# A change to a kernel

A Trainium2 kernel in raw Bass. Each change is traced through the code before it is run; then its result is given, and at the end why.

## The inputs

From the reference program:

~~~python
kernel_name = 'mk_gnn_resnorm_d1_gnn_r32_950bf6'
~~~

The reference program's inputs, by name, type and shape:

~~~text
x: float32 [50000, 128]
src: int32 [50000]
dst: int32 [50000]
edge_attr_3: float32 [50000, 3]
edge_weight: float32 [50000]
L0_gnn_W_up0: float32 [32, 32]
L0_gnn_W_up1: float32 [32, 32]
L0_gnn_mlp_w0: float32 [8, 64]
L0_gnn_mlp_b0: float32 [64]
L0_gnn_mlp_w1: float32 [64, 64]
L0_gnn_mlp_b1: float32 [64]
L0_gnn_mlp_w2: float32 [64, 128]
L0_gnn_mlp_b2: float32 [128]
L0_gnn_W_out0: float32 [64, 32]
L0_gnn_W_out1: float32 [64, 32]
~~~

## The kernel

This version passes the check below. Parts that the changes do not touch are left out, as marked.

~~~python
from contextlib import ExitStack
import concourse.bass as bass
from concourse import mybir
from concourse.alu_op_type import AluOpType as ALU
F32 = mybir.dt.float32
I32 = mybir.dt.int32
ACT = mybir.ActivationFunctionType
AX_X = mybir.AxisListType.X
P = 128
N = 50000
E = 50000
D = 128
MUL = 32
NB = 8
HID = 64
AVG = 16.0
EPS = 1e-5
G = 4
ROWE = G * P
UNITS = -(-E // ROWE)
FULL = E // ROWE
TILES = UNITS * G
PAIRS = UNITS // 2
LAG = 6
RING = 4
SRING = 8
STATS_AFTER = 4
NORM_AFTER = STATS_AFTER + 1
RATE = 3 / 4
FAR = 100.0
DENSE_FROM = 4
SPARE = (G + 1) * P
MIDW = 9 * MUL
ROWS = 13
CHUNK = P * ROWS
CHUNKS = N // CHUNK
REST = N - CHUNKS * CHUNK
PIECE = 625
PIECES = N // PIECE
PIECES_FIRST = 2
ROUNDS = 3
SSTEPS = 5 + 3 * ROUNDS
RSQRT_BITS = float(0x5f3759df)
assert UNITS % 2 == 0 and LAG <= SRING and (UNITS - 2) % SRING == 0 and UNITS <= P and FULL == UNITS - 1 and FULL >= 96
assert NORM_AFTER > STATS_AFTER and NORM_AFTER > RING // 2 and (UNITS - 2) % RING == 0 and CHUNKS % 2 == 0 and PIECES % 2 == 0 and N % PIECE == 0 and REST <= P
def bass_gnn(nc, x, src, dst, edge_vec, edge_len, W_up0, W_up1, w0, b0, w1, b1, w2, b2, W_out0, W_out1, out):
    acc = nc.dram_tensor("acc", (N + SPARE, D), F32, kind="Internal").ap()
    ctx = ExitStack()
    with ctx:
        def sb(name, shape, dt=F32):
            return ctx.enter_context(nc.sbuf_tensor(name, shape, dt))
        def psum(name, shape):
            return ctx.enter_context(nc.psum_tensor(name, shape, F32))
        def sem(name):
            return ctx.enter_context(nc.semaphore(name))
        ident = sb("ident", [P, P])
        backward = sb("backward", [P, P])
        earlier = sb("earlier", [P, P])
        dump_row = sb("dump_row", [P, G], I32)
        dump_rowf = sb("dump_rowf", [P, G])
        zeros = sb("zeros", [P, SPARE // P, D])
        minus_k = sb("minus_k", [P, NB])
        up_raw = sb("up_raw", [P, D])
        up = sb("up", [P, D])
        mlp0_raw = sb("mlp0_raw", [G * NB, 2, 2 * HID])
        mlp0 = sb("mlp0", [G * NB, 2, 2 * HID])
        mlp1 = sb("mlp1", [2 * HID, 2 * HID])
        mlp2 = sb("mlp2", [2 * HID, 2, D])
        start = sb("start", [HID, 2])
        bias0 = sb("bias0", [2 * HID, 1])
# ... lines 71 to 75 left out
        dst_raw = sb("dst_raw", [UNITS, G, P], I32)
        src_rawf = sb("src_rawf", [UNITS, G, P])
        dst_rawf = sb("dst_rawf", [UNITS, G, P])
        len_raw = sb("len_raw", [UNITS, G, P])
        vec_raw = sb("vec_raw", [UNITS, G, P, 3])
        low_raw = sb("low_raw", [UNITS, G])
        high_raw = sb("high_raw", [UNITS, G])
        low = sb("low", [1, UNITS, G])
        high = sb("high", [1, UNITS, G])
        meet = sb("meet", [1, UNITS, G * (G - 1) // 2])
        meet_too = sb("meet_too", [1, UNITS, G * (G - 1) // 2])
        piece_int = sb("piece_int", [1, UNITS], I32)
        pieces = sb("pieces", [1, UNITS])
        meet_unit = sb("meet_unit", [1, UNITS])
        by_index = sb("by_index", [1, PAIRS])
        scatter_orders = sb("scatter_orders", [1, UNITS], I32)
        least = [sb(f"least{k}", [1, 2 * P]) for k in range(2)]
        final_int = sb("final_int", [1, PAIRS], I32)
        rising = sb("rising", [1, PAIRS])
        final = sb("final", [1, 1 + PAIRS])
# ... lines 96 to 101 left out
        index = sb("index", [P, UNITS, 2, G], I32)
        vec_all = sb("vec_all", [P, TILES, 3])
        vec_sq = sb("vec_sq", [P, TILES, 3])
        norm = sb("norm", [P, TILES])
        len_all = sb("len_all", [P, TILES])
        beyond = sb("beyond", [P, TILES])
        len_clip = sb("len_clip", [P, TILES])
        basis_all = sb("basis_all", [P, TILES, NB])
        sender = sb("sender", [P, SRING, G, D])
        basis = sb("basis", [P, 2, G * NB])
# ... lines 112 to 124 left out
        sumT = sb("sumT", [P, 2, G, 2, P])
        msg = sb("msg", [P, RING, G, D])
        total = sb("total", [P, 4, ROWS, D])
        normed = sb("normed", [P, 2, ROWS, D])
# ... lines 129 to 154 left out
        acc_init = [sem(f"acc_init{b}") for b in range(2)]
        spare_rows = sem("spare_rows")
        table_step = sem("table_step")
        scatter_tables = sem("scatter_tables")
        tables = sem("tables")
        dve_pre = sem("dve_pre")
        act_pre = sem("act_pre")
        dump_ready = sem("dump_ready")
        prepared = sem("prepared")
        directions_ready = sem("directions_ready")
        weights = sem("weights")
        zeroed = sem("zeroed")
        index_in = sem("index_in")
        pool_passed = sem("pool_passed")
        sp_passed = sem("sp_passed")
        gathered = [sem(f"gathered{b}") for b in range(2)]
        basis_staged = sem("basis_staged")
        basisT_ps = sem("basisT_ps")
        senderT_ps = sem("senderT_ps")
        dst_ps = sem("dst_ps")
        basisT_ready = sem("basisT_ready")
        senderT_ready = sem("senderT_ready")
        hid0_ps = sem("hid0_ps")
        hid0_ready = sem("hid0_ready")
        hid1_ps = sem("hid1_ps")
# ... lines 180 to 186 left out
        rowf_ready = sem("rowf_ready")
        dve_step = sem("dve_step")
        dve_step_dot = sem("dve_step_dot")
        wts_ready = sem("wts_ready")
        mid_ready = sem("mid_ready")
        sum_ps = [sem(f"sum_ps{r}") for r in range(2)]
        sum_ready = [sem(f"sum_ready{r}") for r in range(2)]
        msg_ps = sem("msg_ps")
        msg_ready = sem("msg_ready")
        scattered = [[sem(f"scattered{b}_{i}") for i in range(G)] for b in range(2)]
        total_in = [sem(f"total_in{b}") for b in range(2)]
        stat_step = sem("stat_step")
        shift_ready = sem("shift_ready")
        stats_ready = sem("stats_ready")
        normed_ready = sem("normed_ready")
        stored = [sem(f"stored{b}") for b in range(2)]
        block = ctx.enter_context(nc.Block())
        WEIGHT_DMAS = 1 + 3 + G + 2 + 2 + 4 + 1 + 4
        def load_edges(engine, arrays):
            for to, v, w in arrays:
                flat = v if w == 1 else v.rearrange("e c -> (e c)")
                rows = to[:, :, :].rearrange("r q p -> r (q p)") if w == 1 else to[:, :, :, :].rearrange("r q p c -> r (q p c)")
                engine.dma_start(rows[0:96, :], flat[0:96 * ROWE * w].rearrange("(r e) -> r e", r=96)
                                 ).then_inc(edges_in, 16)
            engine.wait_ge(cleared, 4)
            for to, v, w in arrays:
                flat = v if w == 1 else v.rearrange("e c -> (e c)")
                rows = to[:, :, :].rearrange("r q p -> r (q p)") if w == 1 else to[:, :, :, :].rearrange("r q p c -> r (q p c)")
                for r0, r1 in ((96, FULL), (FULL, UNITS)):
                    n = (min(E, r1 * ROWE) - r0 * ROWE) * w
                    engine.dma_start(rows[r0:r1, 0:n // (r1 - r0)],
                                     flat[r0 * ROWE * w:r0 * ROWE * w + n].rearrange("(r e) -> r e", r=r1 - r0)
                                     ).then_inc(edges_in, 16)
        def column(v):
            return v.rearrange("(k a) -> k a", a=1)
        def wide(a, axis, n):
            a = a.unsqueeze(axis)
            shape = list(a.shape)
            shape[axis] = n
            return a.broadcast_to(shape)
        def turns(a, w):
            return a.rearrange("p (j w) (q r) -> p w q j r", w=2, r=2)[:, w]
        def row_tiles(a, w):
            return a[:, w:w + 3:2, 0:UNITS].rearrange("p q (j r) -> p q j r", r=2)
        @block.sync
        def _(sp):
            load_edges(sp, [(dst_raw, dst, 1), (vec_raw, edge_vec, 3)])
            sp.wait_ge(zeroed, 1)
            sp.dma_start(acc[N:N + SPARE, :].rearrange("(p k) d -> p k d", p=P), zeros[:, :, :]).then_inc(spare_rows, 16)
            def copy(h, b, waits=True):
                if waits:
                    sp.wait_ge(acc_init[b], 16 * h)
                    sp.sem_inc(sp_passed, 1)
                rows = bass.ds(N - PIECE - (2 * h + b) * PIECE, PIECE)
                to, of = (a[rows, :].rearrange("n d -> (n d)").rearrange("(p f) -> p f", p=P) for a in (acc, x))
                sp.dma_start(to, of).then_inc(acc_init[b], 16)
            for k in range(PIECES_FIRST):
                copy(k // 2, k % 2, waits=k >= 2)
# ... lines 245 to 259 left out
            for h in range(2):
                for k in range(2):
                    w = W_out0 if h == 0 and k == 0 else W_out1
                    sp.dma_start(out_raw[2 * MUL * k:2 * MUL * (k + 1), h, MUL * k:MUL * (k + 1)], w
                                 ).then_inc(loaded, 16)
# ... lines 265 to 270 left out
            def load(h, b):
                c = 2 * h + b
                sp.wait_ge(stats_ready, c + 1)
                sp.wait_ge(normed_ready, c + 1)
                sp.dma_start(total[:, bass.ds(2 * (h % 2) + b, 1), :, :].rearrange("p b r d -> p (b r d)"),
                             acc[bass.ds(N - CHUNK - c * CHUNK, CHUNK), :].rearrange("(p r) d -> p (r d)", p=P)
                             ).then_inc(total_in[b], 16)
            def landed(j):
                for i in range(G):
                    sp.wait_ge(scattered[1][i], 16 * j + 16)
            def store(h, b):
                c = 2 * h + b
                sp.wait_ge(normed_ready, c + 5)
                sp.sem_inc(sp_passed, 1)
                sp.dma_start(out[bass.ds(N - CHUNK - c * CHUNK, CHUNK), :].rearrange("(p r) d -> p (r d)", p=P),
                             normed[:, b, :, :].rearrange("p r d -> p (r d)")).then_inc(stored[b], 16)
            def orders_of(at):
                order = sp.value_load(dense_orders[0:1, bass.ds(at, 1)], min_val=0, max_val=2 * CHUNKS - 2)
                return [(order // 4, b, (order // 2 if b else order) % 2) for b in range(2)]
            def pair(j, stores=True):
                if stores:
                    for h, b, now in orders_of(j + 1):
                        with sp.If(now):
                            store(h, b)
                for h, b, now in orders_of(j + NORM_AFTER):
                    with sp.If(now):
                        landed(j)
                        load(h, b)
            with sp.Fori(0, PAIRS - 1) as j:
                pair(j)
            pair(PAIRS - 1, stores=False)
            landed(PAIRS - 1)
            done = sp.value_load(done_count[0:1, 0:1], min_val=0, max_val=CHUNKS - 1)
            with sp.If(done % 2):
# ... lines 305 to 310 left out
            sp.wait_ge(normed_ready, CHUNKS + 1)
            sp.dma_start(total[0:REST, CHUNKS % 4, 0, :], acc[0:REST, :]).then_inc(total_in[0], 16)
            for b in range(2):
                sp.wait_ge(stored[b], 16 * (CHUNKS // 2 + 2 - b))
        @block.gpsimd
        def _(pool):
# ... lines 317 to 324 left out
            pool.memset(out_raw[:, :, :], 0.0).then_inc(consts, 1)
            for k in range(NB):
                pool.memset(minus_k[:, k:k + 1], float(-k))
            pool.memset(ident[:, :], 0.0)
            pool.memset(backward[:, :], 0.0)
            pool.iota(by_index[:, :], [[1, PAIRS]], base=0, channel_multiplier=0,
                      allow_small_or_imprecise_dtypes=True)
            pool.memset(final[:, :], 0.0)
            pool.memset(dense_orders[:, :], 0)
            for a in least:
                pool.memset(a[:, :], float(N))
            pool.memset(earlier[:, :], 1.0).then_inc(consts, 1)
            pool.wait_ge(consts, 2)
            pool.affine_select(out=ident[:, :], in_=ident[:, :], compare_op=ALU.not_equal, fill=1.0,
                               base=0, pattern=[[-1, P]], channel_multiplier=1).then_inc(consts, 1)
            pool.affine_select(out=backward[:, :], in_=backward[:, :], compare_op=ALU.not_equal, fill=1.0,
                               base=1 - UNITS, pattern=[[1, P]], channel_multiplier=1).then_inc(consts, 1)
            pool.affine_select(out=earlier[:, :], in_=earlier[:, :], compare_op=ALU.is_gt, fill=0.0,
                               base=0, pattern=[[-1, P]], channel_multiplier=1).then_inc(consts, 1)
            def gathers(u):
                if u >= 2:
                    pool.wait_ge(gathered[u % 2], 16 * G * (u // 2))
                if u >= SRING:
                    pool.wait_ge(senderT_ps, u - SRING + 1)
                for i in range(G):
                    pool.indirect_dma_start(sender[:, u % SRING, i, :], None, x,
                                            bass.IndirectOffsetOnAxis(ap=index[:, u, 0, i:i + 1], axis=0)
                                            ).then_inc(gathered[u % 2], 16)
            def scatters(v):
                c = v % 2
                order = pool.value_load(scatter_orders[0:1, v:v + 1], min_val=2, max_val=2 * PIECES - 1)
                pool.wait_ge(acc_init[0], 16 * (order // 4) + 16)
                pool.wait_ge(acc_init[1], 16 * ((order + 2) // 4))
                meets = order % 2
                pool.wait_ge(rows_ready, v + 1)
                pool.wait_ge(msg_ready, v + 1)
                if v >= 1:
                    for i in range(G):
                        pool.wait_ge(scattered[1 - c][i], 16 * ((v + 1) // 2))
                for i in range(G):
                    if i >= 1:
                        if v >= 2:
                            pool.wait_ge(scattered[c][i - 1], 16 * (v // 2) + 16 * meets)
                        else:
                            pool.wait_ge(scattered[c][i - 1], 16)
                    pool.sem_inc(pool_passed, 1)
                    pool.indirect_dma_start(acc, bass.IndirectOffsetOnAxis(ap=index[:, v, 1, i:i + 1], axis=0),
                                            msg[:, v % RING, i, :], None, compute_op=ALU.add
                                            ).then_inc(scattered[c][i], 16)
            pool.wait_ge(index_in, 1)
            for u in range(LAG):
                gathers(u)
            pool.wait_ge(spare_rows, 16)
            pool.wait_ge(scatter_tables, 1)
            for v in range(UNITS):
                if v + LAG < UNITS:
                    gathers(v + LAG)
                scatters(v)
        @block.tensor
        def _(pe):
            pe.wait_ge(consts, 5)
            pe.wait_ge(edges_f32, 1)
            pe.wait_ge(edges_in, 16 * 12)
            for a, to in ((src_rawf, ps_src), (dst_rawf, ps_dst), (len_raw, ps_len)):
                for q in range(G):
                    mm = pe.transpose(to[:, q, 0:UNITS], a[:, q, :], backward[0:UNITS, 0:UNITS])
                mm.then_inc(planes, 1)
            for c, to in enumerate(ps_vec):
                for q in range(G):
                    mm = pe.transpose(to[:, q, 0:UNITS], vec_raw[:, q, :, c], backward[0:UNITS, 0:UNITS])
                mm.then_inc(planes, 1)
            pe.wait_ge(tile_ends, 2)
            for a, to in ((low_raw, ps_low), (high_raw, ps_high)):
                for q in range(G):
                    mm = pe.transpose(to[0:1, q, 0:UNITS], a[:, q:q + 1], backward[0:UNITS, 0:UNITS])
                mm.then_inc(ends_ps, 1)
            pe.wait_ge(weights, 6)
# ... lines 402 to 405 left out
            def turn(u, k):
                b = k % 2
                pe.wait_ge(basis_staged, u + 1)
                if k >= 1:
                    pe.wait_ge(hid1_ready, u)
                pe.transpose(ps_hid[0:G * NB, 2, :], basis[:, b, :], ident[:, :]).then_inc(basisT_ps, 1)
                if k >= 1:
                    pe.wait_ge(same_ready, u)
                for i in range(G):
                    mm = pe.transpose(ps_dst[:, i, :], dst_now[:, b, i:i + 1].broadcast_to([P, P]), ident[:, :])
                mm.then_inc(dst_ps, 1)
                pe.wait_ge(gathered[b], u * (16 * G // 2) + 16 * G - 16 * G * b // 2)
                if k >= 1:
                    pe.wait_ge(senderT_ready, u)
                for i in range(G):
                    mm = pe.transpose(ps_sT[:, P * i:P * (i + 1)], sender[:, k % SRING, i, :], ident[:, :])
                mm.then_inc(senderT_ps, 1)
            def hidden0(u, k):
                b = k % 2
                pe.wait_ge(basisT_ready, u + 1)
                for q in range(2):
                    mm = pe.matmul(ps_hid[:, q, :], mlp0[:, q, :], basisT[:, b, :], start=True, stop=True)
                mm.then_inc(hid0_ps, 1)
            def hidden1(u, k):
                pe.wait_ge(hid0_ready, u + 1)
                pe.matmul(ps_hid[:, 2:4, :], mlp1[:, :], hid0[:, k % 2, :], start=True, stop=True
                          ).then_inc(hid1_ps, 1)
            def project_up(u, k):
                b = k % 2
                pe.wait_ge(senderT_ready, u + 1)
                if k >= 1:
                    pe.wait_ge(up_used, u)
                for i in range(G):
                    mm = pe.matmul(ps_up[:, i, :], senderT[:, b, P * i:P * (i + 1)], up[:, :], start=True, stop=True)
                mm.then_inc(up_ps, 1)
            def radial(u, k):
                b = k % 2
                pe.wait_ge(hid1_ready, u + 1)
                for i in range(G):
                    mm = pe.matmul(ps_wts[:, i, :], hid1[:, b, P * (i // 2):P * (i // 2 + 1)], mlp2[:, i % 2, :],
                                   start=True, stop=True)
                mm.then_inc(wts_ps, 1)
            def sums(v, k, r):
                b = k % 2
                if r == 0:
                    pe.wait_ge(mid_ready, v + 1)
                if k >= 1:
                    pe.wait_ge(sum_ready[r], v)
                for i in range(2):
                    for h in range(2):
                        mm = pe.matmul(ps_sum[r][:, i, h, :], mid[:, b, 2 * r + i, P * h:P * (h + 1)],
                                       same[:, b, 2 * r + i, :], start=True, stop=True)
                mm.then_inc(sum_ps[r], 1)
            def project_out(v, k):
                b = k % 2
                if k >= 1:
                    pe.wait_ge(msg_ready, v)
                for i in range(G):
                    if i % 2 == 0:
                        pe.wait_ge(sum_ready[i // 2], v + 1)
                    for h in range(2):
                        mm = pe.matmul(ps_msg[:, i, 2 * MUL * h:2 * MUL * (h + 1)], sumT[:, b, i, h, :],
                                       outw[:, h, :], start=True, stop=True)
                mm.then_inc(msg_ps, 1)
# ... lines 470 to 490 left out
                    unit(SRING * j + k, SRING + k)
            unit(UNITS - 2, UNITS - 2)
            unit(UNITS - 1, UNITS - 1, following=False)
            unit(UNITS, UNITS, tail=True)
        @block.scalar
        def _(act):
            load_edges(act, [(src_raw, src, 1), (len_raw, edge_len, 1)])
            for b in range(2):
                act.dma_start(start[:, b:b + 1], column(b0)).then_inc(stored[b], 16)
            len_units = len_all[:, :].rearrange("p (v i) -> p v i", i=G)
            vec_units = vec_all[:, :, :].rearrange("p (v i) c -> p v i c", i=G)
            for k, (a, to) in enumerate([(ps_len, len_units)] + [(ps_vec[c], vec_units[:, :, :, c]) for c in range(3)]):
                act.wait_ge(planes, 3 + k)
                for w in range(2):
                    mm = act.copy(turns(to, w), row_tiles(a, w))
                mm.then_inc(act_planes, 1)
            act.wait_ge(dve_pre, 3)
            for k in range(NB):
                mm = act.activation(basis_all[:, :, k], len_clip[:, :], ACT.Square, scale=float(NB - 1),
# ... lines 510 to 519 left out
            for k in range(4):
                for h in range(2):
                    rows = slice(MUL * k, MUL * (k + 1))
                    y = 3 ** 0.5 if k == 2 or (k == 0 and h == 1) else 1.0
                    mm = act.mul(outw[rows, h, :], out_raw[rows, h, :], by * y)
                mm.then_inc(weights, 1)
            def stage(u, k):
                b = k % 2
                act.copy(basis[:, b, :].rearrange("p (i k) -> p i k", k=NB), basis_all[:, bass.ds(u * G, G), :])
                act.copy(dst_now[:, b, :], dst_all[:, bass.ds(u, 1), :].rearrange("p v i -> p (v i)")
                         ).then_inc(basis_staged, 1)
            def sums_out(v, k, r):
                b = k % 2
                act.wait_ge(sum_ps[r], v + 1)
                act.copy(sumT[:, b, 2 * r:2 * r + 2, :, :], ps_sum[r][:, :, :, :]).then_inc(sum_ready[r], 1)
            def msg_out(v, k):
                b = k % 2
                act.wait_ge(msg_ps, v + 1)
                slot = bass.ds(v % RING, 1)
                if k >= RING:
                    for i in range(G):
                        act.wait_ge(scattered[b][i], 8 * (v - b) - 8 * RING + 16)
                act.copy(msg[:, slot, :, 0:MUL].rearrange("p s i k -> p (s i) k"), ps_msg[:, :, 0:MUL])
                act.copy(msg[:, slot, :, MUL:D].rearrange("p s i (k c) -> p (s i) c k", c=3),
                         ps_msg[:, :, MUL:D].rearrange("p i (c k) -> p i c k", c=3)).then_inc(msg_ready, 1)
            def turned(u, k, stage_next=True):
                b = k % 2
                act.wait_ge(basisT_ps, u + 1)
                act.copy(basisT[:, b, :], ps_hid[0:G * NB, 2, :]).then_inc(basisT_ready, 1)
                act.wait_ge(senderT_ps, u + 1)
                act.copy(senderT[:, b, :], ps_sT[:, :]).then_inc(senderT_ready, 1)
                if stage_next:
                    stage(u + 2, k)
            def silu0(u, k):
                act.wait_ge(hid0_ps, u + 1)
                act.activation(hid0[:, k % 2, :], ps_hid[:, 0:2, :].rearrange("p q e -> p (q e)"), ACT.Silu,
                               bias=bias0[:, :]).then_inc(hid0_ready, 1)
# ... lines 557 to 578 left out
            def normalise(h, b, part, rows=ROWS, parts=P, store=False):
                c = 2 * h + b
                if part == 0:
                    act.wait_ge(shift_ready, c + 1)
                    act.wait_ge(stored[b], 16 * h + 16)
                quarter = bass.ds(2 * (h % 2) + b, 1)
                half = (rows + 1) // 2
                for r in (range(half, rows) if part else range(half)):
                    mm = act.activation(normed[0:parts, b, r, :],
                                        total[0:parts, quarter, r, :].rearrange("p b d -> p (b d)"), ACT.Identity,
                                        scale=rstd[0:parts, b, r:r + 1], bias=shift[0:parts, b, r:r + 1])
                if part == 0 and rows > 1:
                    return
                mm.then_inc(normed_ready, 1)
                if not store:
                    return
                act.wait_ge(normed_ready, c + 5)
                if parts == P:
                    to = out[bass.ds(N - CHUNK - c * CHUNK, CHUNK), :].rearrange("(p r) d -> p (r d)", p=P)
                    act.dma_start(to, normed[:, b, :, :].rearrange("p r d -> p (r d)")).then_inc(stored[b], 16)
                else:
                    act.dma_start(out[0:parts, :], normed[0:parts, b, 0, :]).then_inc(stored[b], 16)
            def pair(j, k):
                order = act.value_load(dense_orders[0:1, bass.ds(j, 1)], min_val=0, max_val=2 * CHUNKS - 2)
                for part in range(2):
                    def dense():
                        for b in range(2):
                            with act.If((order // 2 if b else order) % 2):
                                normalise(order // 4, b, part)
                    unit(2 * j + part, k + part, meanwhile=dense)
            stage(0, 0)
            stage(1, 1)
            turned(0, 0)
            first = RING // 2 + 1
            for u in range(2 * first):
                unit(u, u)
# ... lines 615 to 623 left out
                    normalise(done // 2, 1, part, store=True)
            with act.If(CHUNKS - 1 - done):
                with act.Fori((done + 1) // 2, CHUNKS // 2) as h:
                    for b in range(2):
                        for part in range(2):
                            normalise(h, b, part, store=True)
            normalise(CHUNKS // 2, 0, 0, 1, REST, store=True)
        @block.vector
        def _(dve):
            dve.memset(zeros[:, :, :], 0.0).then_inc(zeroed, 1)
            dve.wait_ge(edges_in, 16 * 12)
            dve.tensor_copy(src_rawf[:, :, :], src_raw[:, :, :])
            dve.tensor_copy(dst_rawf[:, :, :], dst_raw[:, :, :]).then_inc(edges_f32, 1)
            dve.wait_ge(edges_f32, 1)
            dve.tensor_reduce(low_raw[:, :], dst_rawf[:, :, :], AX_X, ALU.min).then_inc(tile_ends, 1)
            dve.tensor_reduce(high_raw[:, :], dst_rawf[:, :, :], AX_X, ALU.max).then_inc(tile_ends, 1)
            dve.wait_ge(planes, 1)
            for w in range(2):
                mm = dve.tensor_copy(turns(index[:, 0:UNITS, 0, :], w), row_tiles(ps_src, w))
# ... lines 643 to 647 left out
            for w in range(2):
                dve.tensor_scalar(turns(low[:, :, :], w), row_tiles(ps_high[0:1, :, :], w), -1.0, float(N - 1),
                                  ALU.mult, ALU.add)
                mm = dve.tensor_scalar(turns(high[:, :, :], w), row_tiles(ps_low[0:1, :, :], w), -1.0, float(N - 1),
                                       ALU.mult, ALU.add)
            mm.then_inc(prepared, 1)
            dve.wait_ge(act_planes, 4)
# ... lines 655 to 659 left out
            dve.wait_ge(act_planes, 4)
            dve.tensor_scalar(len_clip[:, :], len_all[:, :], 0.0, 1.0, ALU.max, ALU.min).then_inc(dve_pre, 1)
            dve.tensor_scalar(beyond[:, :], len_all[:, :], 1.0, FAR, ALU.is_gt, ALU.mult).then_inc(dve_pre, 1)
            dve.wait_ge(dve_pre, 2)
            dve.tensor_tensor(len_clip[:, :], len_clip[:, :], beyond[:, :], ALU.add).then_inc(dve_pre, 1)
            dve.tensor_tensor(vec_sq[:, :, :], vec_all[:, :, :], vec_all[:, :, :], ALU.mult).then_inc(dve_pre, 1)
            dve.wait_ge(dve_pre, 4)
            dve.tensor_reduce(norm[:, :], vec_sq[:, :, :], AX_X, ALU.add).then_inc(dve_pre, 1)
            def directions():
                dve.wait_ge(act_pre, 3)
                dve.tensor_scalar(norm[:, :], norm[:, :], 1e-12, None, ALU.add).then_inc(dve_pre, 1)
                dve.wait_ge(dve_pre, 6)
                dve.reciprocal(norm[:, :], norm[:, :]).then_inc(dve_pre, 1)
                dve.wait_ge(dve_pre, 7)
                dve.tensor_tensor(vec_all[:, :, :], vec_all[:, :, :], wide(norm[:, :], 2, 3), ALU.mult
                                  ).then_inc(directions_ready, 1)
                dve.wait_ge(directions_ready, 1)
            steps = [0]
            def link(ins):
                steps[0] += 1
                ins.then_inc(table_step, 1)
                dve.wait_ge(table_step, steps[0])
            def make_scatter_orders():
                at = 0
                for apart in range(1, G):
                    n = G - apart
                    dve.tensor_tensor(meet[:, :, at:at + n], high[:, :, 0:n], low[:, :, apart:G], ALU.is_ge)
                    mm = dve.tensor_tensor(meet_too[:, :, at:at + n], high[:, :, apart:G], low[:, :, 0:n], ALU.is_ge)
                    at += n
                link(mm)
                link(dve.tensor_tensor(meet[:, :, :], meet[:, :, :], meet_too[:, :, :], ALU.mult))
                link(dve.tensor_reduce(meet_unit[:, :], meet[:, :, :], AX_X, ALU.max))
                link(dve.tensor_reduce(pieces[:, :], high[:, :, :], AX_X, ALU.max))
                link(dve.tensor_scalar(piece_int[:, :], pieces[:, :], -(PIECE - 1) / 2, 1.0 / PIECE, ALU.add, ALU.mult))
                link(dve.tensor_copy(pieces[:, :], piece_int[:, :]))
                link(dve.tensor_scalar(pieces[:, :], pieces[:, :], 1.0, float(PIECES - 1), ALU.max, ALU.min))
                dve.scalar_tensor_tensor(out=scatter_orders[:, :], in0=pieces[:, :], scalar=2.0, in1=meet_unit[:, :],
                                         op0=ALU.mult, op1=ALU.add).then_inc(scatter_tables, 1)
            def make_dense_orders():
                link(dve.tensor_reduce(least[0][:, 0:UNITS], low[:, :, :], AX_X, ALU.min))
                link(dve.tensor_copy(least[1][:, 0:UNITS], least[0][:, 1:UNITS + 1]))
                now, reach = 1, 1
                link(dve.tensor_scalar(least[0][:, 0:UNITS], least[1][:, 0:UNITS], float(N), None, ALU.min))
                now = 0
                while reach < UNITS:
                    link(dve.tensor_tensor(least[1 - now][:, 0:UNITS], least[now][:, 0:UNITS],
                                           least[now][:, reach:UNITS + reach], ALU.min))
                    now, reach = 1 - now, 2 * reach
                by_pair = least[now][:, 0:UNITS].rearrange("p (j b) -> p j b", b=2)[:, :, 1]
                link(dve.tensor_scalar(final_int[:, :], by_pair, -(CHUNK - 1) / 2, 1.0 / CHUNK, ALU.add, ALU.mult))
                link(dve.tensor_copy(rising[:, :], final_int[:, :]))
                link(dve.tensor_scalar(rising[:, :], rising[:, :], float(CHUNKS - 1), None, ALU.min))
                link(dve.memset(rising[:, 0:DENSE_FROM], 0.0))
                link(dve.scalar_tensor_tensor(out=least[0][:, P:P + PAIRS], in0=by_index[:, :], scalar=-RATE,
                                              in1=rising[:, :], op0=ALU.mult, op1=ALU.add))
                now, reach = 0, 1
                while reach < PAIRS:
                    link(dve.tensor_tensor(least[1 - now][:, P:P + PAIRS], least[now][:, P:P + PAIRS],
                                           least[now][:, P - reach:P + PAIRS - reach], ALU.min))
                    now, reach = 1 - now, 2 * reach
                link(dve.scalar_tensor_tensor(out=least[now][:, P:P + PAIRS], in0=by_index[:, :], scalar=RATE,
                                              in1=least[now][:, P:P + PAIRS], op0=ALU.mult, op1=ALU.add))
                link(dve.tensor_scalar(final_int[:, :], least[now][:, P:P + PAIRS], -0.4, None, ALU.add))
                link(dve.tensor_copy(final[:, 1:1 + PAIRS], final_int[:, :]))
                for k, after in enumerate((0, STATS_AFTER, NORM_AFTER)):
                    dve.tensor_copy(done_count[:, k:k + 1], final[:, PAIRS - after:PAIRS - after + 1])
                link(dve.tensor_tensor(fresh[:, :], final[:, 1:1 + PAIRS], final[:, 0:PAIRS], ALU.subtract))
                link(dve.tensor_scalar(rising[:, :], final[:, 1:1 + PAIRS], -1.0, 0.0, ALU.add, ALU.max))
                link(dve.tensor_scalar(final_int[:, :], rising[:, :], -0.5, 0.5, ALU.add, ALU.mult))
                link(dve.tensor_copy(half_chunk[:, :], final_int[:, :]))
                link(dve.scalar_tensor_tensor(out=rising[:, :], in0=half_chunk[:, :], scalar=-2.0, in1=rising[:, :],
                                              op0=ALU.mult, op1=ALU.add))
                link(dve.scalar_tensor_tensor(out=fresh[:, :], in0=rising[:, :], scalar=1.0, in1=fresh[:, :],
                                              op0=ALU.add, op1=ALU.mult))
                dve.scalar_tensor_tensor(out=dense_orders[:, NORM_AFTER:NORM_AFTER + PAIRS], in0=half_chunk[:, :],
                                         scalar=4.0, in1=fresh[:, :], op0=ALU.mult, op1=ALU.add).then_inc(tables, 1)
                dve.wait_ge(tables, 1)
            make_scatter_orders()
            dve.wait_ge(loaded, 16 * WEIGHT_DMAS)
            def equal_receivers(u, k):
                b = k % 2
                dst_col = dst_all[:, bass.ds(u, 1), :].rearrange("p v i -> p (v i)")
                dve.wait_ge(dst_ps, u + 1)
                if k >= 2:
# ... lines 744 to 747 left out
                for i in range(G):
                    mm = dve.tensor_tensor_reduce(junk[:, b, i, :], same[:, b, i, :], earlier[:, :], 1.0, 0.0,
                                                  ALU.mult, ALU.add, count[:, b, i:i + 1])
                mm.then_inc(counted, 1)
            def receiver_rows(u, k, step):
                b = k % 2
                if step == 0:
                    dve.wait_ge(counted, u + 1)
                    dve.scalar_tensor_tensor(out=rowf[:, b, :], in0=count[:, b, :], scalar=1.0,
                                             in1=gap_all[:, bass.ds(u, 1), :].rearrange("p v i -> p (v i)"),
                                             op0=ALU.min, op1=ALU.mult).then_inc(rowf_ready, 1)
                else:
                    dve.wait_ge(rowf_ready, u + 1)
                    dve.tensor_tensor(index[:, bass.ds(u, 1), 1, :].rearrange("p s i -> p (s i)"),
                                      rowf[:, b, :], dst_all[:, bass.ds(u, 1), :].rearrange("p v i -> p (v i)"),
                                      ALU.add).then_inc(rows_ready, 1)
            def products(u, k):
                b = k % 2
                y = vec_all[:, bass.ds(u * G, G), :]
                w, md = wts[:, b, :, :], mid[:, b, :, :]
                s, v = ps_up[:, :, 0:MUL], ps_up[:, :, MUL:D].rearrange("p i (c k) -> p i c k", c=3)
                pairs = md[:, :, 0:8 * MUL].rearrange("p i (c k) -> p i c k", c=4)
                pj = proj[:, b, :, :].rearrange("p i (c k) -> p i c k", c=3)
                dve.wait_ge(up_ps, u + 1)
                dve.tensor_tensor(pj, v, wide(y, 3, MUL), ALU.mult).then_inc(dve_step, 1)
                receiver_rows(u, k, 0)
                dve.wait_ge(dve_step, 2 * u + 1)
                dve.tensor_reduce(dot[:, b, :, :], pj.rearrange("p i c k -> p i k c"), AX_X, ALU.add
                                  ).then_inc(dve_step_dot, 1)
                receiver_rows(u, k, 1)
                dve.wait_ge(wts_ps, u + 1)
                dve.tensor_tensor(w, ps_wts[:, :, :], wide(bias2[:, :], 1, G), ALU.add).then_inc(wts_ready, 1)
                dve.wait_ge(wts_ready, u + 1)
                dve.tensor_tensor(md[:, :, 8 * MUL:9 * MUL], w[:, :, MUL:2 * MUL], s, ALU.mult
                                  ).then_inc(dve_step, 1)
                dve.tensor_tensor(md[:, :, 0:MUL], w[:, :, 0:MUL], s, ALU.mult)
# ... lines 784 to 791 left out
            def unit(u, k, following=True):
                products(u, k)
                if following:
                    equal_receivers(u + 1, k + 1)
            def moments(h, b, rows=ROWS, parts=P):
                c = 2 * h + b
                quarter = bass.ds(2 * (h % 2) + b, 1)
                dve.wait_ge(total_in[b], 16 * h + 16)
                for r in range(rows):
                    mm = dve.bn_stats(stats[0:parts, r, :], total[0:parts, quarter, r, :].rearrange("p b d -> p (b d)"))
                mm.then_inc(stats_ready, 1)
            def statistics(h, b, rows=ROWS, parts=P):
# ... lines 804 to 814 left out
                dve.scalar_tensor_tensor(out=gs, in0=hg, scalar=0.25, in1=hg, op0=ALU.mult, op1=ALU.mult)
                dve.tensor_scalar(vr, vr, 1.0 / D, EPS, ALU.mult, ALU.add).then_inc(stat_step, 1)
                dve.wait_ge(stat_step, step + 2)
                dve.tensor_tensor(vr, vr, gs, ALU.add).then_inc(stat_step, 1)
# ... lines 819 to 821 left out
                dve.wait_ge(normed_ready, c + 3)
                dve.tensor_scalar(rs.bitcast(I32), bt, -1.0, RSQRT_BITS, ALU.mult, ALU.add).then_inc(stat_step, 1)
                for k in range(ROUNDS):
                    dve.wait_ge(stat_step, step + 5 + 3 * k)
                    dve.tensor_tensor(gs, rs, rs, ALU.mult).then_inc(stat_step, 1)
                    dve.wait_ge(stat_step, step + 6 + 3 * k)
                    dve.scalar_tensor_tensor(out=gs, in0=gs, scalar=-0.5, in1=vr, op0=ALU.mult, op1=ALU.mult
# ... lines 829 to 835 left out
            def pair(j, k, last=False):
                order = dve.value_load(dense_orders[0:1, bass.ds(j + NORM_AFTER - STATS_AFTER, 1)], min_val=0,
                                       max_val=2 * CHUNKS - 2)
                for part in range(2):
                    unit(2 * j + part, k + part, following=part == 0 or not last)
                    for b in range(2):
                        with dve.If((order // 2 if b else order) % 2):
                            (statistics if part else moments)(order // 4, b)
# ... lines 844 to 862 left out
_INS = ['x', 'src', 'dst', 'edge_attr_3', 'edge_weight', 'L0_gnn_W_up0', 'L0_gnn_W_up1', 'L0_gnn_mlp_w0',
        'L0_gnn_mlp_b0', 'L0_gnn_mlp_w1', 'L0_gnn_mlp_b1', 'L0_gnn_mlp_w2', 'L0_gnn_mlp_b2', 'L0_gnn_W_out0',
        'L0_gnn_W_out1']
def kernel(**inputs):
# ... lines 867 to 872 left out
    for name in _INS:
        a = _np.ascontiguousarray(inputs[name])
        arrays[f"in_{name}_dram"] = a
        args.append(nc.dram_tensor(f"in_{name}_dram", a.shape, _mybir.dt.from_np(a.dtype), kind="ExternalInput").ap())
    args.append(nc.dram_tensor("out_0_dram", (N, D), F32, kind="ExternalOutput").ap())
# ... lines 878 to 881 left out
~~~

## The check

Each version is built for the chip and then run in the instruction-level simulator with its race detector on. The run must end, and the outputs must be finite and agree with the reference within bounds. A version can fail by a data race, a semaphore race, a deadlock, NaN or inf, wrong values, a read of memory that it has not written, or a refusal by the build. The simulator fills memory that was never written with NaN and refuses most reads of bytes that still belong to an earlier tile.

## Change 1, to the kernel above

~~~diff
--- before.py
+++ after.py
@@ -58,7 +58,7 @@
         earlier = sb("earlier", [P, P])
         dump_row = sb("dump_row", [P, G], I32)
         dump_rowf = sb("dump_rowf", [P, G])
-        zeros = sb("zeros", [P, SPARE // P, D])
+        zeros = sb("zeros", [P, D])
         minus_k = sb("minus_k", [P, NB])
         up_raw = sb("up_raw", [P, D])
         up = sb("up", [P, D])
@@ -82,8 +82,8 @@
         high_raw = sb("high_raw", [UNITS, G])
         low = sb("low", [1, UNITS, G])
         high = sb("high", [1, UNITS, G])
-        meet = sb("meet", [1, UNITS, G * (G - 1) // 2])
-        meet_too = sb("meet_too", [1, UNITS, G * (G - 1) // 2])
+        meet = sb("meet", [1, 2, TILES])
+        meet_too = sb("meet_too", [1, 2, TILES])
         piece_int = sb("piece_int", [1, UNITS], I32)
         pieces = sb("pieces", [1, UNITS])
         meet_unit = sb("meet_unit", [1, UNITS])
@@ -225,14 +225,14 @@
             shape[axis] = n
             return a.broadcast_to(shape)
         def turns(a, w):
-            return a.rearrange("p (j w) (q r) -> p w q j r", w=2, r=2)[:, w]
+            return a.rearrange("p (j w) (r q) -> p w q j r", w=2, r=2)[:, w]
         def row_tiles(a, w):
             return a[:, w:w + 3:2, 0:UNITS].rearrange("p q (j r) -> p q j r", r=2)
         @block.sync
         def _(sp):
             load_edges(sp, [(dst_raw, dst, 1), (vec_raw, edge_vec, 3)])
             sp.wait_ge(zeroed, 1)
-            sp.dma_start(acc[N:N + SPARE, :].rearrange("(p k) d -> p k d", p=P), zeros[:, :, :]).then_inc(spare_rows, 16)
+            sp.dma_start(acc[N + G * P:N + SPARE, :], zeros[:, :]).then_inc(spare_rows, 16)
             def copy(h, b, waits=True):
                 if waits:
                     sp.wait_ge(acc_init[b], 16 * h)
@@ -277,7 +277,7 @@
                              ).then_inc(total_in[b], 16)
             def landed(j):
                 for i in range(G):
-                    sp.wait_ge(scattered[1][i], 16 * j + 16)
+                    sp.wait_ge(scattered[1][i], 16 * j + 32)
             def store(h, b):
                 c = 2 * h + b
                 sp.wait_ge(normed_ready, c + 5)
@@ -331,6 +331,7 @@
                       allow_small_or_imprecise_dtypes=True)
             pool.memset(final[:, :], 0.0)
             pool.memset(dense_orders[:, :], 0)
+            pool.memset(meet[:, :, :], 0.0)
             for a in least:
                 pool.memset(a[:, :], float(N))
             pool.memset(earlier[:, :], 1.0).then_inc(consts, 1)
@@ -341,41 +342,44 @@
                                base=1 - UNITS, pattern=[[1, P]], channel_multiplier=1).then_inc(consts, 1)
             pool.affine_select(out=earlier[:, :], in_=earlier[:, :], compare_op=ALU.is_gt, fill=0.0,
                                base=0, pattern=[[-1, P]], channel_multiplier=1).then_inc(consts, 1)
+            def landed(n):
+                return scattered[n // G % 2][n % G], 16 * (n // G // 2) + 32
             def gathers(u):
-                if u >= 2:
-                    pool.wait_ge(gathered[u % 2], 16 * G * (u // 2))
                 if u >= SRING:
                     pool.wait_ge(senderT_ps, u - SRING + 1)
                 for i in range(G):
+                    if u >= 1:
+                        pool.wait_ge(gathered[(u - 1) % 2], 16 * G * ((u - 1) // 2) + 16 * (i + 1))
                     pool.indirect_dma_start(sender[:, u % SRING, i, :], None, x,
                                             bass.IndirectOffsetOnAxis(ap=index[:, u, 0, i:i + 1], axis=0)
                                             ).then_inc(gathered[u % 2], 16)
             def scatters(v):
-                c = v % 2
                 order = pool.value_load(scatter_orders[0:1, v:v + 1], min_val=2, max_val=2 * PIECES - 1)
                 pool.wait_ge(acc_init[0], 16 * (order // 4) + 16)
                 pool.wait_ge(acc_init[1], 16 * ((order + 2) // 4))
                 meets = order % 2
                 pool.wait_ge(rows_ready, v + 1)
                 pool.wait_ge(msg_ready, v + 1)
-                if v >= 1:
-                    for i in range(G):
-                        pool.wait_ge(scattered[1 - c][i], 16 * ((v + 1) // 2))
-                for i in range(G):
-                    if i >= 1:
-                        if v >= 2:
-                            pool.wait_ge(scattered[c][i - 1], 16 * (v // 2) + 16 * meets)
-                        else:
-                            pool.wait_ge(scattered[c][i - 1], 16)
+                for i in range(G):
+                    n = G * v + i
+                    if n >= 3:
+                        pool.wait_ge(*landed(n - 3))
+                    for of in (n - 2, n - 1) if i == 0 else (n - 1,):
+                        if of >= 0:
+                            to, count_after = landed(of)
+                            pool.wait_ge(to, count_after - 16 + 16 * meets)
                     pool.sem_inc(pool_passed, 1)
                     pool.indirect_dma_start(acc, bass.IndirectOffsetOnAxis(ap=index[:, v, 1, i:i + 1], axis=0),
                                             msg[:, v % RING, i, :], None, compute_op=ALU.add
-                                            ).then_inc(scattered[c][i], 16)
+                                            ).then_inc(scattered[v % 2][i], 16)
             pool.wait_ge(index_in, 1)
             for u in range(LAG):
                 gathers(u)
             pool.wait_ge(spare_rows, 16)
             pool.wait_ge(scatter_tables, 1)
+            for b in range(2):
+                for i in range(G):
+                    pool.wait_ge(scattered[b][i], 16)
             for v in range(UNITS):
                 if v + LAG < UNITS:
                     gathers(v + LAG)
@@ -497,6 +501,11 @@
             load_edges(act, [(src_raw, src, 1), (len_raw, edge_len, 1)])
             for b in range(2):
                 act.dma_start(start[:, b:b + 1], column(b0)).then_inc(stored[b], 16)
+            act.wait_ge(zeroed, 1)
+            for b in range(2):
+                for i in range(G):
+                    act.dma_start(acc[bass.ds(N + i * P + b * (P // 2), P // 2), :], zeros[0:P // 2, :]
+                                  ).then_inc(scattered[b][i], 16)
             len_units = len_all[:, :].rearrange("p (v i) -> p v i", i=G)
             vec_units = vec_all[:, :, :].rearrange("p (v i) c -> p v i c", i=G)
             for k, (a, to) in enumerate([(ps_len, len_units)] + [(ps_vec[c], vec_units[:, :, :, c]) for c in range(3)]):
@@ -538,7 +547,7 @@
                 slot = bass.ds(v % RING, 1)
                 if k >= RING:
                     for i in range(G):
-                        act.wait_ge(scattered[b][i], 8 * (v - b) - 8 * RING + 16)
+                        act.wait_ge(scattered[b][i], 8 * (v - b) - 8 * RING + 32)
                 act.copy(msg[:, slot, :, 0:MUL].rearrange("p s i k -> p (s i) k"), ps_msg[:, :, 0:MUL])
                 act.copy(msg[:, slot, :, MUL:D].rearrange("p s i (k c) -> p (s i) c k", c=3),
                          ps_msg[:, :, MUL:D].rearrange("p i (c k) -> p i c k", c=3)).then_inc(msg_ready, 1)
@@ -630,7 +639,7 @@
             normalise(CHUNKS // 2, 0, 0, 1, REST, store=True)
         @block.vector
         def _(dve):
-            dve.memset(zeros[:, :, :], 0.0).then_inc(zeroed, 1)
+            dve.memset(zeros[:, :], 0.0).then_inc(zeroed, 1)
             dve.wait_ge(edges_in, 16 * 12)
             dve.tensor_copy(src_rawf[:, :, :], src_raw[:, :, :])
             dve.tensor_copy(dst_rawf[:, :, :], dst_raw[:, :, :]).then_inc(edges_f32, 1)
@@ -680,15 +689,18 @@
                 ins.then_inc(table_step, 1)
                 dve.wait_ge(table_step, steps[0])
             def make_scatter_orders():
-                at = 0
-                for apart in range(1, G):
-                    n = G - apart
-                    dve.tensor_tensor(meet[:, :, at:at + n], high[:, :, 0:n], low[:, :, apart:G], ALU.is_ge)
-                    mm = dve.tensor_tensor(meet_too[:, :, at:at + n], high[:, :, apart:G], low[:, :, 0:n], ALU.is_ge)
-                    at += n
+                lo, hi = (a[:, :, :].rearrange("p v i -> p (v i)") for a in (low, high))
+                for apart in range(1, 3):
+                    n = TILES - apart
+                    dve.tensor_tensor(meet[:, apart - 1, apart:TILES], hi[:, 0:n], lo[:, apart:TILES], ALU.is_ge)
+                    mm = dve.tensor_tensor(meet_too[:, apart - 1, apart:TILES], hi[:, apart:TILES], lo[:, 0:n], ALU.is_ge)
                 link(mm)
-                link(dve.tensor_tensor(meet[:, :, :], meet[:, :, :], meet_too[:, :, :], ALU.mult))
-                link(dve.tensor_reduce(meet_unit[:, :], meet[:, :, :], AX_X, ALU.max))
+                for apart in range(1, 3):
+                    mm = dve.tensor_tensor(meet[:, apart - 1, apart:TILES], meet[:, apart - 1, apart:TILES],
+                                           meet_too[:, apart - 1, apart:TILES], ALU.mult)
+                link(mm)
+                link(dve.tensor_tensor(meet[:, 0, :], meet[:, 0, :], meet[:, 1, :], ALU.max))
+                link(dve.tensor_reduce(meet_unit[:, :], meet[:, 0, :].rearrange("p (v i) -> p v i", i=G), AX_X, ALU.max))
                 link(dve.tensor_reduce(pieces[:, :], high[:, :, :], AX_X, ALU.max))
                 link(dve.tensor_scalar(piece_int[:, :], pieces[:, :], -(PIECE - 1) / 2, 1.0 / PIECE, ALU.add, ALU.mult))
                 link(dve.tensor_copy(pieces[:, :], piece_int[:, :]))
~~~

### Trace

1. The diff hunk by hunk.
 - `zeros` shrinks to [P, D].
 - `meet` and `meet_too` become [1, 2, TILES] (392 columns per row).
 - `turns` splits i as `(r q)` instead of `(q r)`.
 - SP zeroes only acc rows N+512..N+639, on `spare_rows`.
 - SP `landed` rises by 16 to `16 * j + 32`.
 - Pool gains a memset of `meet`.
 - Pool gets `landed(n)`. `gathers` drops its per-unit wait and gains a per-DMA wait on `gathered`. `scatters` waits by flat tile number n, and the loop start waits for `scattered` to reach 16.
 - ACT issues eight DMAs that zero acc rows N..N+511 and add 16 to each `scattered[b][i]`.
 - `msg_out` rises by 16.
 - DVE clears the smaller `zeros` and builds `meet` over flat tile pairs at distance 1 and 2.

2. `zeros` and the spare rows. SP writes 128 rows from `zeros[:, :]` (128 partitions × 128), after `zeroed`. ACT writes `N + i * P + b * 64`, 64 rows each, for i = 0..3 and b = 0..1, which covers N..N+511 once. Together that is 640 = SPARE rows with no overlap. Both engines wait on `zeroed`, and DVE's first instruction increments it. Pool waits for `spare_rows` 16 and for all eight `scattered` at 16 before its first scatter, so both the bytes and the semaphore base are ordered.

3. `meet`: who writes each byte first? Pool clears it all ahead of the `earlier` memset that increments `consts`. PE waits for `consts` 5 before the transposes that feed `planes`, and DVE waits for `planes` before any table work. On partition 0 the `meet` memset precedes the `earlier` memset in Pool's queue. `meet_too` is read only over `apart:TILES`, the range just written. Columns 0 and 0..1 of the two `meet` rows keep Pool's zeros. No unwritten byte is read.

4. The DVE arithmetic. With apart = 1, n = 391, and column t holds hi[t-1] >= lo[t] times hi[t] >= lo[t-1]. With apart = 2, n = 390 and column t compares t-2. `link` separates compare, product, max and reduce. The final view [1, 98, 4] reduces to `meet_unit` [1, 98]. `steps[0]` counts the extra link. In-place operands have equal access patterns. This closes.

5. `turns`. Tile i = 2r + q of unit 2j + w now takes plane w + 2q of row 2j + r. The set of tiles in a unit is unchanged, so `pieces` and the per-unit minima are unchanged too. Printed users (`index`, `low`, `high`, `len_units`, `vec_units`) all go through `turns`; lines 643-647 and 655-659 are left out. The view still has three free dimensions, with strides q 1, j 8, r 2 in `low`.

6. Can two scatters to one row be in flight together? Tile n waits on `landed(n - 3)`, so tiles n-3 and below have landed, since n-1 waited for n-4 and so on. At v = 0: n = 1 waits for `scattered[0][0]` >= 16 + 16·meets, n = 2 for `scattered[0][1]`, and n = 3 for `scattered[0][0]` >= 32. At v = 1, i = 0, n = 4: it waits for tile 1 (>= 32), then tiles 2 and 3 if meets is set. For i = 1, tile n-2 was the n-1 of i = 0, already waited for. So only pairs at distance 1 and 2 can overlap in time, and those are what `meet` covers. How duplicates map to dump rows is set in left-out lines; zeroing four groups of P rows fits one group per i, and tile n-4 has landed in any case.

7. Scatter semaphore values. Tile n's previous use of its semaphore is n-8, which landed before n is issued, so one DMA is in flight per `scattered[b][i]`. With meets = 0 the value `count_after - 16` has already been reached. In the last unit, 97, the wait can reach 16·48 + 32 = 800, and the total is 16 + 49·16 = 800. SP at j = 48 waits for 800. `msg_out` at v = 4 waits for 32, which is unit 0 landed. At v = 97 it waits for 8·96 - 32 + 32 = 768, which is unit 93: 16·46 + 32 = 768. The counts agree. SP's wait for all four i of unit 2j+1 implies the earlier tiles: tile 8j+7 waited for 8j+4, and 8j+4..8j+6 waited for 8j+1..8j+3.

8. Does the ACT base increment race with a scatter increment? Pool's eight waits for 16 precede every scatter, so no. The mix of an ACT-issued and a Pool-issued DMA on one semaphore is sequential. The semaphore is 0 at its first DMA use.

9. `gathers`, run by hand. At u = 0 no wait applies; four `indirect_dma_start` go out back to back, each adding 16 to the same `gathered[0]`. At u = 1, i = 0: `pool.wait_ge(gathered[0], 16)`. At i = 1 it is 32, at i = 2 it is 48, at i = 3 it is 64. Which increments produce 16? All four unit-0 DMAs are unwaited and in flight together. The Trainium skill's DMA page says two DMAs through one engine or queue are not ordered in completion, and that a count shared by DMAs in flight can be filled by the early engine completions of another. So 16 can be one whole DMA or a mixture of parts of four. Only 64 is unambiguous.

10. Is the set of pending increments ever narrowed to one? At u = 1, i = 1 the wait for 32 follows a wait for 16 that identified no particular DMA, so three or four may be pending. For u = 2, `gathered[1]` is waited for at 16, 32 and 48 while unit 1's four DMAs share it; nothing about unit 1's individual gathers is waited on by identity. Middle trip u = 50: `gathered[1]` at 64·24 + 16 with unit 49's four DMAs possibly pending. Last, u = 97: `gathered[0]` at 64·48 + 16. The pattern holds on every unit.

11. Does data depend on the partial waits? The `sender` slot is guarded by `senderT_ps`, and PE waits for the full count: for b = 0, 32u + 64. Before unit u issues, i = 3 of unit u-1 waited for 64·((u-2)//2) + 64, so all of unit u-2 landed and the parity semaphore carries one unit at a time. No wrong data, hang or overflow follows; the partial waits act as a throttle. The ambiguity itself remains: a wait that different increments can meet. The removed line waited only at multiples of 16·G, where no such ambiguity exists.

12. Deadlock check. Pool's gather waits need only earlier gathers. Scatter waits need earlier scatters, `msg_ready`, `acc_init` and `rows_ready`. ACT's eight zeroing DMAs precede its compute. No cycle shows in the printed lines.

13. Weighing. The scatter rework is consistent in count and order, and the tables agree. The one exposed place is `gathered[(u - 1) % 2], ... + 16 * (i + 1)`, first met at u = 1, i = 0, where the threshold is fillable by any of four unordered DMA increments on every schedule. A detector that checks semaphore waits would likely report it early, as a semaphore race. The remaining doubt is whether a harmless throttle is accepted because Pool issued all four increments on one queue.

Verdict before the run: it fails with a semaphore race (chance of passing: 36 in 100).

### Result

The version failed with a semaphore race.

~~~text
SemaphoreRace: Pool (I-582) waits for semaphore $125 gathered0 >= 16, which can be met by Pool (I-570) (incremented it to 16) and also by Pool (I-579) (incremented it to 64): on hardware the wait may pass after either.
~~~

## Trying a fix

Step 9 found it. Pool (I-582) is unit 1's wait for gathered0 >= 16; Pool (I-570) and Pool (I-579), likely unit 0's first and last gathers, can both meet it. A repair needs one semaphore per column i, with PE's wait recounted to match.

~~~diff
--- before.py
+++ after.py
@@ -168,5 +168,5 @@
         pool_passed = sem("pool_passed")
         sp_passed = sem("sp_passed")
-        gathered = [sem(f"gathered{b}") for b in range(2)]
+        gathered = [sem(f"gathered{i}") for i in range(G)]
         basis_staged = sem("basis_staged")
         basisT_ps = sem("basisT_ps")
@@ -350,8 +350,8 @@
                 for i in range(G):
                     if u >= 1:
-                        pool.wait_ge(gathered[(u - 1) % 2], 16 * G * ((u - 1) // 2) + 16 * (i + 1))
+                        pool.wait_ge(gathered[i], 16 * u)
                     pool.indirect_dma_start(sender[:, u % SRING, i, :], None, x,
                                             bass.IndirectOffsetOnAxis(ap=index[:, u, 0, i:i + 1], axis=0)
-                                            ).then_inc(gathered[u % 2], 16)
+                                            ).then_inc(gathered[i], 16)
             def scatters(v):
                 order = pool.value_load(scatter_orders[0:1, v:v + 1], min_val=2, max_val=2 * PIECES - 1)
@@ -419,5 +419,6 @@
                     mm = pe.transpose(ps_dst[:, i, :], dst_now[:, b, i:i + 1].broadcast_to([P, P]), ident[:, :])
                 mm.then_inc(dst_ps, 1)
-                pe.wait_ge(gathered[b], u * (16 * G // 2) + 16 * G - 16 * G * b // 2)
+                for i in range(G):
+                    pe.wait_ge(gathered[i], 16 * u + 16)
                 if k >= 1:
                     pe.wait_ge(senderT_ready, u)
~~~

Gather i of unit u starts only after `gathered[i]` reaches 16 * u, so each semaphore has one DMA in flight and at most four gathers are pending. PE waits for 16 * u + 16 on all four, and unit u + 1's increments come after that count. Two more semaphores are needed. A left-out use of `gathered` or a hidden fault in the reworked scatters is the remaining risk; the printed scatter counts agree. Chance of passing: 83 in 100.

The patched version stopped with an error in the simulator.

~~~text
RuntimeError: Attempt to update semaphore #156 scattered0_0 in software dma but it must start at 0 and instead its value is 16
~~~

### A second try, on top of the first

The race on gathered0 no longer stops the run; an error that it hid now shows. ACT's eight zeroing DMAs each raise a `scattered[b][i]` from 0 to 16 before Pool's first scatter there. A Pool DMA is a software DMA, and its semaphore must start at 0, but scattered0_0 stands at 16. Step 8 took the mix for harmless because the semaphore was 0 for ACT's DMA. The same slip is on all eight. The zeroing DMAs fit on `spare_rows`, which is waited for only at its full total, 16 + 8 * 16 = 144. Every `scattered` count then drops by 16. For a tile below 2 * G the conditional wait would become one for 0 and count no increment, so that wait has to ask for the landed tile, as the first two units did before.

~~~diff
--- before.py
+++ after.py
@@ -278,5 +278,5 @@
             def landed(j):
                 for i in range(G):
-                    sp.wait_ge(scattered[1][i], 16 * j + 32)
+                    sp.wait_ge(scattered[1][i], 16 * j + 16)
             def store(h, b):
                 c = 2 * h + b
@@ -344,5 +344,5 @@
                                base=0, pattern=[[-1, P]], channel_multiplier=1).then_inc(consts, 1)
             def landed(n):
-                return scattered[n // G % 2][n % G], 16 * (n // G // 2) + 32
+                return scattered[n // G % 2][n % G], 16 * (n // G // 2) + 16
             def gathers(u):
                 if u >= SRING:
@@ -368,5 +368,5 @@
                         if of >= 0:
                             to, count_after = landed(of)
-                            pool.wait_ge(to, count_after - 16 + 16 * meets)
+                            pool.wait_ge(to, count_after - 16 + 16 * meets if of >= 2 * G else count_after)
                     pool.sem_inc(pool_passed, 1)
                     pool.indirect_dma_start(acc, bass.IndirectOffsetOnAxis(ap=index[:, v, 1, i:i + 1], axis=0),
@@ -376,9 +376,6 @@
             for u in range(LAG):
                 gathers(u)
-            pool.wait_ge(spare_rows, 16)
+            pool.wait_ge(spare_rows, 16 + 16 * 2 * G)
             pool.wait_ge(scatter_tables, 1)
-            for b in range(2):
-                for i in range(G):
-                    pool.wait_ge(scattered[b][i], 16)
             for v in range(UNITS):
                 if v + LAG < UNITS:
@@ -507,5 +504,5 @@
                 for i in range(G):
                     act.dma_start(acc[bass.ds(N + i * P + b * (P // 2), P // 2), :], zeros[0:P // 2, :]
-                                  ).then_inc(scattered[b][i], 16)
+                                  ).then_inc(spare_rows, 16)
             len_units = len_all[:, :].rearrange("p (v i) -> p v i", i=G)
             vec_units = vec_all[:, :, :].rearrange("p (v i) c -> p v i c", i=G)
@@ -549,5 +546,5 @@
                 if k >= RING:
                     for i in range(G):
-                        act.wait_ge(scattered[b][i], 8 * (v - b) - 8 * RING + 32)
+                        act.wait_ge(scattered[b][i], 8 * (v - b) - 8 * RING + 16)
                 act.copy(msg[:, slot, :, 0:MUL].rearrange("p s i k -> p (s i) k"), ps_msg[:, :, 0:MUL])
                 act.copy(msg[:, slot, :, MUL:D].rearrange("p s i (k c) -> p (s i) c k", c=3),
~~~

Each `scattered` semaphore is now raised only by Pool and starts at 0. Unit 97 ends at 16 * 49 = 784, which is what SP asks for at j = 48; `msg_out` asks for 752 at v = 97, which is unit 93. Only the full 144 passes Pool's wait on `spare_rows`, so order between SP and ACT does not matter. A left-out wait on these semaphores, or a further fault in the reworked tables, remains possible but less likely. Chance of passing: 83 in 100.

The patched version passed the check.

The pass confirms both causes and the new counts together; no run tested a hunk alone, and the patched version was not run on a chip. The patch cures both faults. It gives up the early overlap: waits on tiles 0 to 7 ignore `meets`. "A repair needs one semaphore per column" is too strong: a full wait on the previous unit would identify its gathers too. The conditional wait would become one for 0 only where `meets` is 0, and "has to ask for the landed tile" is untested, since no run tried a wait for 0.

## Why change 1 failed

The deciding rule is in the message and on the Trainium skill's DMA page: DMAs in flight are unordered, and a shared count can be filled by parts of several. The kernel before the change also shared the semaphore among four gathers, but waited only at multiples of 64, where all the gathers counted have landed.

On a chip the wait could pass early, but the printed code shows no harm: PE waits for the whole unit, `sender` reuse is held by `senderT_ps`, and the 64 at i = 3 closes each unit.

The second rule is in the simulator's message, and the same page asks for a dedicated semaphore that is 0 at first DMA use. It applies to Pool's first software DMA on each `scattered[b][i]`: an earlier DMA from ACT's queue uses up that zero, however well its wait is ordered. Before the change only Pool's scatters raised these semaphores, and the zeroing had `spare_rows` to itself. With the base gone, the patch gives the tiles of the first two units their own case, much as the earlier kernel did with `if v >= 2` and `else`.

The trace in hindsight. Step 9 decided the first failure. Step 11 correctly found the partial waits to be a throttle without data harm, and the removed wait to be at multiples of 64. The result settles step 13's doubt: issuing all four increments from Pool's one queue does not excuse the wait.

Step 8 is right that the waits order the base before the scatters, but wrong to accept the mix: the semaphore is 0 for ACT's DMA and 16 for Pool's first one, which the first patched run refused. Step 13's "one exposed place" is therefore false too. Step 7's counts were consistent with a base of 16; the patched version has each of them 16 lower.

Step 12 is false in one detail: gather waits do not need only earlier gathers, since from u = SRING `pool.wait_ge(senderT_ps, u - SRING + 1)` also needs PE's transposes. This had no bearing on either failure.

The patched version leaves the tables and `turns` as the change has them, and they passed with the rest. Step 6 left the dump rows, and step 5 two groups of lines, to left-out code.

To carry over. When a wait on a semaphore shared by several DMAs in flight is moved from the full total to a partial count, list which increments can reach that count; only a total that needs every one of them identifies what has landed. When a semaphore is given a base count, check also which kind of DMA raises it first: the first software DMA on it must find it at 0.
